# A change to a kernel

A Trainium2 kernel in Tile. Each change is traced through the code before it is run; then its result is given, and at the end why.

## The inputs

From the reference program:

~~~python
kernel_name = 'mk_seq_preln_d1_jaxref_r8_1b1e2f'
_drawn_inputs = setup_inputs
def setup_inputs(seed: int=0):
    np.random.seed(seed)
    _w = jnp.asarray
    def _L0_attn_setup():
        import jax, jax.numpy as jnp
        import numpy as np
        B, T, D = (2, 256, 128)
        H = 16
        HD = D // H
        key = jax.random.key(seed)
        ks = jax.random.split(key, 6)
        s = D ** (-0.5)
        x = jax.random.normal(ks[0], (B, T, D), dtype=jnp.float32)
        Wq = jax.random.normal(ks[1], (D, D), dtype=jnp.float32) * s
        Wk = jax.random.normal(ks[2], (D, D), dtype=jnp.float32) * s
        Wv = jax.random.normal(ks[3], (D, D), dtype=jnp.float32) * s
        Wo = jax.random.normal(ks[4], (D, D), dtype=jnp.float32) * s
        bo = jnp.zeros((D,), dtype=jnp.float32)
        return {'x': x, 'Wq': Wq, 'Wk': Wk, 'Wv': Wv, 'Wo': Wo, 'bo': bo}
    _L0_attn_in = _L0_attn_setup()
    def _L0_ffn_setup():
        import jax, jax.numpy as jnp
        import numpy as np
        TEMPERATURE = 1.0
        TOPK = 2
        key = jax.random.key(seed)
        ks = jax.random.split(key, 6)
        S, B, H, F, E = (256, 4, 128, 512, 8)
        x = jax.random.normal(ks[0], (S, B, H), dtype=jnp.float32)
        gate_w = jax.random.normal(ks[1], (E, H), dtype=jnp.float32) * (1.0 / np.sqrt(H))
        w1 = jax.random.normal(ks[2], (E, H, F), dtype=jnp.float32) * (1.0 / np.sqrt(H))
        b1 = jnp.zeros((E, F), dtype=jnp.float32)
        w2 = jax.random.normal(ks[3], (E, F, H), dtype=jnp.float32) * (1.0 / np.sqrt(F))
        b2 = jnp.zeros((E, H), dtype=jnp.float32)
        return {'x': x, 'gate_w': gate_w, 'w1': w1, 'b1': b1, 'w2': w2, 'b2': b2}
    _L0_ffn_in = _L0_ffn_setup()
    _d = {'L0_attn_x': _L0_attn_in['x'], 'L0_attn_Wq': _L0_attn_in['Wq'], 'L0_attn_Wk': _L0_attn_in['Wk'], 'L0_attn_Wv': _L0_attn_in['Wv'], 'L0_attn_Wo': _L0_attn_in['Wo'], 'L0_attn_bo': _L0_attn_in['bo'], 'L0_ffn_gate_w': _L0_ffn_in['gate_w'], 'L0_ffn_w1': _L0_ffn_in['w1'], 'L0_ffn_b1': _L0_ffn_in['b1'], 'L0_ffn_w2': _L0_ffn_in['w2'], 'L0_ffn_b2': _L0_ffn_in['b2']}
    _x0 = _d['L0_attn_x']
    _d['L0_attn_x'] = jax.random.normal(jax.random.fold_in(jax.random.key(seed), 1), (8, 512, 128), dtype=_x0.dtype)
    del _x0
    return _d
def setup_inputs(seed=0):
    import zlib
    import numpy as np
    out = dict(_drawn_inputs(seed))
    spreads = {'L0_attn_bo': (0.0, 0.1), 'L0_ffn_b1': (0.0, 0.274), 'L0_ffn_b2': (0.0, 0.1)}
    factors = {}
    for name, (base, spread) in spreads.items():
        noise = np.random.default_rng([zlib.crc32(name.encode()), seed]).standard_normal(out[name].shape)
        drawn = base * np.exp(spread * noise) if base else spread * noise
        out[name] = jnp.asarray(drawn.astype(out[name].dtype))
    for name, factor in factors.items():
        out[name] = (out[name] * factor).astype(out[name].dtype)
    return out
~~~

## The kernel

This version passes the check below. Parts that the changes do not touch are left out, as marked.

~~~python
from contextlib import ExitStack
import concourse.bass as bass
import concourse.tile as tile
from concourse import mybir
from concourse.bass import ts
from concourse.masks import make_identity, make_causal_mask
from concourse._compat import with_exitstack
F32 = mybir.dt.float32
I32 = mybir.dt.int32
BF16 = mybir.dt.bfloat16
AF = mybir.ActivationFunctionType
ALU = mybir.AluOpType
AX = mybir.AxisListType
PSUM = bass.MemoryType.PSUM
DRAM = bass.MemoryType.DRAM
P = 128
EPS = 1e-5
NEG = -1e30
@with_exitstack
def preln_attn_moe(ctx: ExitStack, tc: tile.TileContext, x, wq, wk, wv, wo, bo,
                   gate_w, w1, b1, w2, b2, out):
    nc = tc.nc
    V = nc.vector
    B, T, D = x.shape
    E, _, F = w1.shape
    H, HD = 16, 8
    NT = T // P
    G, HG = 4, 4
    NP = H // 2
    FC = F // P
    SCALE = HD ** -0.5
    KS = 72
    LEAD = 0.55
    WARM = 40
    XB = 4
    S_UNITS = (
# ... lines 37 to 40 left out
    T_UNITS = (
# ... lines 42 to 45 left out
    GROUPS = ((0, 1, 2, 3), (4, 5, 6), (7,))
    def tiles_of(n):
        return (2 * n * T + E * (P - 1)) // P
    MAXT = max(tiles_of(len(g)) for g in GROUPS)
    WROW = F + FC
    const = ctx.enter_context(tc.tile_pool(name="const", bufs=1))
    work = ctx.enter_context(tc.tile_pool(name="work", bufs=2))
    small = ctx.enter_context(tc.tile_pool(name="small", bufs=2))
    dram = ctx.enter_context(tc.tile_pool(name="dram", bufs=2, space=DRAM))
    slots = ctx.enter_context(tc.tile_pool(name="slots", bufs=1, space=DRAM))
    ps_sc = ctx.enter_context(tc.tile_pool(name="ps_sc", bufs=4, space=PSUM))
    ps_mm = ctx.enter_context(tc.tile_pool(name="ps_mm", bufs=3, space=PSUM))
    ps_o = ctx.enter_context(tc.tile_pool(name="ps_o", bufs=1, space=PSUM))
    def load_x(b):
        t = const.tile([P, NT, D], F32, tag=f"x{b}", name=f"x_{b}")
        nc.sync.dma_start(out=t, in_=x[b].rearrange("(c p) d -> p c d", p=P))
        return t
    xt = {0: load_x(0)}
    def load_w(w, name):
        t = const.tile([P, D], F32, tag=name, name=name)
        nc.sync.dma_start(out=t, in_=w)
        return t
    wq_sb, wk_sb = load_w(wq, "wq_sb"), load_w(wk, "wk_sb")
    wv_sb, wo_sb = load_w(wv, "wv_sb"), load_w(wo, "wo_sb")
    bo_sb = const.tile([P, D], F32, tag="bo", name="bo_sb")
    nc.sync.dma_start(out=bo_sb, in_=bo.partition_broadcast(P))
    xt[1] = load_x(1)
    ident = const.tile([P, P], F32, tag="ident", name="ident")
    make_identity(nc, ident)
    ident_bf = const.tile([P, P], BF16, tag="identbf", name="ident_bf")
    nc.vector.tensor_copy(ident_bf, ident)
    mask = const.tile([P, P], F32, tag="mask", name="mask")
    make_causal_mask(nc, mask, mask_val=NEG)
    mask_bf = const.tile([P, 2, P], BF16, tag="maskbf", name="mask_bf")
    for k in range(2):
        nc.vector.tensor_copy(mask_bf[:, k, :], mask)
    mhalf = const.tile([P, NT], F32, tag="mhalf", name="mhalf")
    nc.gpsimd.memset(mhalf, -0.5)
    ones = const.tile([P, E], F32, tag="ones", name="ones")
    nc.vector.memset(ones, 1.0)
    rev = const.tile([P, NT, E], F32, tag="rev", name="rev")
    VC = HD + 1
    q2_buf, k2_buf, va_buf, pm_buf = [], [], [], []
    ones_bf = const.tile([P, P], BF16, tag="onesbf", name="ones_bf")
    nc.gpsimd.memset(ones_bf, 1.0)
    zeros = const.tile([P, P], F32, tag="zeros", name="zeros")
    nc.gpsimd.memset(zeros, 0.0)
    def packed_buffers(k):
        q2 = const.tile([P, H, T], BF16, tag=f"q2{k}", name=f"q2{k}")
        k2 = const.tile([P, H, T], BF16, tag=f"k2{k}", name=f"k2{k}")
        nc.sync.dma_start(out=k2[KS : KS + 2], in_=ones_bf)
        q2_buf.append(q2)
        k2_buf.append(k2)
        va = const.tile([P, NT, H, VC], F32, tag=f"va{k}", name=f"va{k}")
        nc.gpsimd.memset(va[:, :, :, HD:], 1.0)
        va_buf.append(va)
        pm = const.tile([P, HG, 4, 4], F32, tag=f"pm{k}", name=f"pm{k}")
        nc.gpsimd.memset(pm, NEG)
        pm_buf.append(pm)
    packed_buffers(0)
    def mm_tile(name):
        return ps_mm.tile([P, T], F32, tag="mm", name=name)
    lower_bf = const.tile([P, P], BF16, tag="lowerbf", name="lower_bf")
    number = const.tile([1, MAXT, E], F32, tag="number", name="number")
    gwT = const.tile([P, E], F32, tag="gwT", name="gwT")
    b1T = const.tile([P, E, FC], F32, tag="b1T", name="b1T")
    wrows = slots.tile([E, P, WROW], F32, tag="wrows", name="wrows")
    w2_sb = const.tile([P, FC * E * D], F32, tag="w2", name="w2_sb")
    b2_sb = const.tile([3, E * D], BF16, tag="b2", name="b2_sb")
    xs, ys = [], []
    for k, g in enumerate(GROUPS):
        n = tiles_of(len(g))
        xs.append(slots.tile([n * P, D], F32, tag=f"xs{k}", name=f"xs{k}"))
        ys.append(slots.tile([n * P, D], F32, tag=f"ys{k}", name=f"ys{k}"))
    def setup():
        yield -0.95
        packed_buffers(1)
        yield -0.5
        nc.gpsimd.memset(lower_bf, 1.0)
        nc.gpsimd.affine_select(
            out=lower_bf, in_=lower_bf, pattern=[[1, P]], compare_op=ALU.is_gt,
            fill=0.0, base=0, channel_multiplier=-1,
        )
        nc.gpsimd.iota(
            number, pattern=[[1, MAXT], [0, E]], base=0, channel_multiplier=0,
            allow_small_or_imprecise_dtypes=True,
        )
        for e in range(E):
            nc.gpsimd.memset(rev[:, :, e : e + 1], float(E - e))
        gw_raw = const.tile([E, D], F32, tag="gwraw", name="gw_raw")
        nc.sync.dma_start(out=gw_raw, in_=gate_w)
        b1_raw = const.tile([E * FC, P], F32, tag="b1raw", name="b1_raw")
        nc.sync.dma_start(out=b1_raw, in_=b1.rearrange("e (c f) -> (e c) f", f=P))
        b2_raw = const.tile([E, D], F32, tag="b2raw", name="b2_raw")
        nc.sync.dma_start(out=b2_raw, in_=b2)
        yield 0.4
        for dst, src, n in ((gwT, gw_raw, E), (b1T, b1_raw, E * FC)):
            pt = mm_tile(f"setup_{dst.name}")
            nc.tensor.transpose(pt[:, :n], src, ident[:n, :n])
            nc.vector.tensor_copy(
                dst if n == E else dst.rearrange("p e c -> p (e c)"), pt[:, :n]
            )
        yield 0.5
        nc.sync.dma_start(
            out=wrows[:, :, F:].rearrange("e p c -> p e c"), in_=b1T
        )
        left = b2_raw
        for l in range(3):
            part = const.tile([E, D], BF16, tag=f"b2p{l}", name=f"b2p{l}")
            V.tensor_copy(part, left)
            nc.sync.dma_start(out=b2_sb[l : l + 1], in_=part)
            if l < 2:
                rest = const.tile([E, D], F32, tag=f"b2r{l}", name=f"b2r{l}")
                V.tensor_tensor(rest, left, part, ALU.subtract)
                left = rest
        pieces = []
        for e in range(E):
            pieces.append((wrows[e, :, 0:F], w1[e]))
            pieces.append((
                w2_sb.rearrange("p (c e h) -> p c e h", c=FC, e=E)[:, :, e],
                w2[e].rearrange("(c p) h -> p c h", p=P),
            ))
        for k in range(len(GROUPS)):
            n = xs[k].shape[0] // P
            for c in range(0, n, 4):
                m = min(4, n - c)
                pieces.append((
                    xs[k].rearrange("(c p) d -> p c d", p=P)[:, c : c + m],
                    zeros.unsqueeze(1).to_broadcast([P, m, D]),
                ))
        for n, (dst, src) in enumerate(pieces):
            yield 0.6 + 0.085 * n
            nc.sync.dma_start(out=dst, in_=src)
    def layernorm_T(src, name, t):
        stats = small.tile([P, NT, 6], F32, tag="stats", name=f"stats_{name}")
        mv = small.tile([P, NT, 2], F32, tag="mv", name=f"mv_{name}")
        for c in range(NT):
            nc.vector.bn_stats(stats[:, c, :], src[:, c, :])
            nc.vector.bn_aggr(mv[:, c, :], stats[:, c, :])
        rstd = small.tile([P, NT], F32, tag="rstd", name=f"rstd_{name}")
        ve = small.tile([P, NT], F32, tag="ve", name=f"ve_{name}")
        nc.vector.tensor_scalar(ve, mv[:, :, 1], EPS, None, ALU.add)
        nc.gpsimd.tensor_tensor(rstd, ve, mhalf, ALU.pow)
        yield t[0]
        xn = work.tile(
            [P, NT, D], F32, tag=f"xn{name[0]}", name=f"xn_{name}",
            bufs=1 if name[0] == "a" else XB,
        )
        for c in range(NT):
            nc.vector.tensor_scalar(
                xn[:, c, :], src[:, c, :], mv[:, c, 0:1], rstd[:, c : c + 1],
                ALU.subtract, ALU.mult,
            )
        yield t[1]
        pt = mm_tile(f"xnTp_{name}")
        for c in range(NT):
            nc.tensor.transpose(pt[:, ts(c, P)], xn[:, c, :], ident)
        xnT = work.tile([P, T], F32, tag=f"xnT{name[0]}", name=f"xnT_{name}", bufs=1)
        nc.scalar.copy(xnT, pt)
        return xn, xnT
    packed, shifted, attended, added = set(), set(), set(), set()
    def project():
        by_fours = []
        for n, w in (("wq4", wq_sb), ("wk4", wk_sb)):
            w4 = const.tile([P, D], F32, tag=n, name=n)
# ... lines 211 to 213 left out
            )
            by_fours.append(w4)
        for b in range(B):
            yield b - 1.8
            if 0 < b < B - 1:
                xt[b + 1] = load_x(b + 1)
            yield b - 1.60
            _, xnT = yield from layernorm_T(xt[b], f"a{b}", (b - 1.49, b - 1.42))
            yield b - 1.36
            if b == 0:
                q_parts = slots.tile([G, 5, HD, HG, T], BF16, tag="qparts", name="qparts_0")
                k_parts = slots.tile([G, 3, HD, HG, T], BF16, tag="kparts", name="kparts_0")
            else:
                q_parts = dram.tile([5, HD, H, T], BF16, tag="qparts", name=f"qparts_{b}")
                k_parts = dram.tile([3, HD, H, T], BF16, tag="kparts", name=f"kparts_{b}")
            part, rest, pq = {}, {}, {}
            def dense(s, w):
                pq[s] = mm_tile(f"pq_{b}_{s}")
                if b == 0:
                    w = by_fours[s]
                nc.tensor.matmul(pq[s], lhsT=w, rhs=xnT, start=True, stop=True)
                part[s] = work.tile([P, 3, T], BF16, tag="part", name=f"part_{b}_{s}")
                nc.scalar.copy(part[s][:, 0, :], pq[s])
            def first_rest(s):
                rest[s] = work.tile([P, T], F32, tag="rest", name=f"rest_{b}_{s}")
                nc.vector.tensor_tensor(rest[s], pq[s], part[s][:, 0, :], ALU.subtract)
            def last_parts(s):
                nc.scalar.copy(part[s][:, 1, :], rest[s])
                (nc.vector if b == 0 and s == 1 else nc.gpsimd).tensor_tensor(
                    part[s][:, 2, :], rest[s], part[s][:, 1, :], ALU.subtract
                )
            queue = (nc.sync, nc.scalar if b == 0 else nc.sync)
            def to_dram(s, dst, places):
                for c, place in places:
                    queue[s].dma_start(
                        out=dst[place].rearrange("d h t -> h d t"),
                        in_=part[s][:, c, :],
                    )
            def all_to_dram(s, dst, g):
                for m, at in ((3, 0), (2, 3))[: 2 - s]:
                    queue[s].dma_start(
                        out=dst[g, at : at + m].rearrange("c d h t -> (d h) c t"),
                        in_=part[s][ts(g, HG * HD), 0:m, :],
                    )
            def pack(s, g=None):
                dst, src = ((q2_buf, q_parts), (k2_buf, k_parts))[s]
                n = slice(0, H) if g is None else slice(HG * g, HG * g + HG)
                for r in range(3):
                    o = r if s == 0 else 0
                    queue[s].dma_start(
                        out=dst[b % 2][24 * r : 24 * r + 24, n],
                        in_=(src if g is None else src[g])[o : o + 3].rearrange(
                            "c d h t -> (c d) h t"
                        ),
                    )
# ... lines 269 to 322 left out
    def shifts():
        late = []
        def transposed(b, g, nh):
            pt = mm_tile(f"nmTp_{b}_{g}").bitcast(BF16)
            nc.tensor.transpose(
                pt[:32, :P], nh.rearrange("p l n u t -> p (l n u t)"), ident_bf
            )
            nmT = small.tile([32, P], BF16, tag="nmT", name=f"nmT_{b}_{g}")
            nc.scalar.copy(nmT, pt[:32, :P])
            late.append(lambda: rows(b, g, nmT))
        def rows(b, g, nmT):
            for l in range(2):
                (nc.scalar if b == 0 else nc.sync).dma_start(
                    out=q2_buf[b % 2][KS + l : KS + l + 1, HG * g : HG * g + HG],
                    in_=nmT[16 * l : 16 * l + 16],
                )
            shifted.add((b, g, 2))
        for b in range(B):
            for g in range(G):
# ... lines 342 to 346 left out
                for pr in range(2):
                    n = 2 * g + pr
                    for i, unit in enumerate(S_UNITS):
                        yield t0 + (3 * pr + i) / 24
                        for v, bank in enumerate(unit):
                            ps = ps_sc.tile(
# ... lines 353 to 381 left out
                nm = small.tile([P, 2, 2, NT], F32, tag="nm", name=f"nm_{b}_{g}")
# ... lines 383 to 388 left out
                nh = small.tile([P, 2, 2, 2, NT], BF16, tag="nh", name=f"nh_{b}_{g}")
# ... lines 390 to 397 left out
    def in_order(ins):
        for last in (selects[0], indirect[0]):
            if last is not None:
                tc.add_manual_dep(
                    ins.ins, last.ins.name,
                    mybir.DependencyInfo(
                        mybir.DependencyClass.NoSync, mybir.DependencyReason.DATA
                    ),
                    reason="what GpSimd was given before goes first",
                )
        indirect[0] = ins
    def attend():
        products, late, on = [], [], {}
        po = ps_o.tile([P, T], F32, tag="po", name="po")
        V.memset(po, 0.0)
        def go_on():
            ready = late[:1]
            del late[:1]
            if products:
                products.pop(0)()
            for step in ready:
                step()
        def at_cols(pt, unit, u, at, W):
            v = u if len(unit) == 2 else 0
            return pt[:, v, at : at + W]
        def product(b, g, pts, unit, first, last):
            va = va_buf[b % 2]
            for j in sorted({j for bank in unit for _, j, _ in bank}):
                W = T - j * P
# ... lines 427 to 438 left out
            if last:
                ob = work.tile([P, T], F32, tag="ob", name=f"ob_{b}_{g}", bufs=1)
# ... lines 441 to 444 left out
        def divide(b, ob, g):
            if g == 0:
                on[b] = work.tile([P, NT, D], F32, tag="on", name=f"on_{b}", bufs=1)
# ... lines 448 to 451 left out
            rd = small.tile([P, NT * HG], F32, tag="rd", name=f"rd_{b}_{g}")
# ... lines 453 to 463 left out
        def out_T(b):
            pt = mm_tile(f"oTp_{b}")
            for t in range(NT):
                nc.tensor.transpose(pt[:, ts(t, P)], on[b][:, t, :], ident)
            oT = work.tile([P, T], F32, tag="oT", name=f"oT_{b}", bufs=1)
            nc.scalar.copy(oT, pt)
            late.append(lambda: out_project(b, oT))
        def out_project(b, oT):
            pp = mm_tile(f"pp_{b}")
            for t in range(NT):
                nc.tensor.matmul(
                    pp[:, ts(t, P)], lhsT=oT[:, ts(t, P)], rhs=wo_sb, start=True,
                    stop=True,
                )
            nc.vector.tensor_tensor(
                xt[b], pp.rearrange("p (c d) -> p c d", c=NT), xt[b], ALU.add
            )
        for b in range(B):
            for g in range(G):
# ... lines 483 to 485 left out
                for i, unit in enumerate(T_UNITS):
                    pts = []
                    for pr in range(2):
                        yield b + g / G + (2 * i + pr + 0.5) / 24
                        n = 2 * g + pr
                        pt = work.tile(
                            [P, 2, T], F32, tag="pt", name=f"pt_{b}_{n}_{i}", bufs=6
                        )
                        for v, bank in enumerate(unit):
                            ps = ps_sc.tile(
# ... lines 496 to 525 left out
    gate = const.tile([P, B, 2, NT], F32, tag="gate", name="gate")
    pick = const.tile([P, B, 2, NT * E], F32, tag="pick", name="pick")
    rank = const.tile([P, B, NT * E], F32, tag="rank", name="rank")
    xn2, carry, slot, owner, begin, scatters = {}, {}, {}, {}, {}, {}
    def route():
        for b in range(B):
            group = next(g for g in GROUPS if b in g)
            now = [b + 1.24]
            def soon(step=0.03 if b == B - 1 else 0.035):
                now[0] += step
                return now[0]
# ... lines 537 to 547 left out
            def t8(tag, dtype=F32):
                return small.tile([P, NT, E], dtype, tag=tag, name=f"{tag}_{b}", bufs=1)
            def t1(tag):
                return small.tile([P, NT], F32, tag=tag, name=f"{tag}_{b}", bufs=1)
            def wide(a):
                return a.unsqueeze(2).to_broadcast([P, NT, E])
# ... lines 554 to 587 left out
            before = small.tile([P, NT + 1, E], BF16, tag="before", name=f"before_{b}")
# ... lines 589 to 612 left out
    def dispatch(k, soon):
        group = GROUPS[k]
        b0, n = group[0], len(group)
        nt = tiles_of(n)
        pc = mm_tile(f"pc_{k}")
        nc.tensor.matmul(
            pc[:, :E], lhsT=ones_bf, rhs=carry[group[-1]], start=True, stop=True
        )
        def row(tag, dtype=F32):
            return small.tile([P, E], dtype, tag=tag, name=f"{tag}_{k}", bufs=1)
        up = row("up", I32)
        V.tensor_scalar(up, pc[:, :E], float(P - 1), None, ALU.add)
        V.tensor_scalar(up, up, 7, None, ALU.arith_shift_right)
        tiles = row("tiles")
        V.tensor_copy(tiles, up)
        ends = row("ends")
        V.tensor_tensor_scan(ends, ones, tiles, 0.0, ALU.mult, ALU.add)
        first = row("first")
        V.tensor_tensor(first, ends, tiles, ALU.subtract)
        V.tensor_scalar(first, first, float(P), None, ALU.mult)
        at = small.tile([P, n * NT, E], F32, tag="at", name=f"at_{k}", bufs=1)
        V.tensor_tensor(
            at, rank[:, b0 : b0 + n, :].rearrange("p b (c e) -> p (b c) e", e=E),
            first.unsqueeze(1).to_broadcast([P, n * NT, E]), ALU.add,
        )
        slot[k] = small.tile([P, 2, n * NT], I32, tag="slot", name=f"slot_{k}", bufs=len(GROUPS))
        yield soon()
        for j in range(2):
            mine = small.tile(
                [P, n * NT, E], F32, tag="mine", name=f"mine_{k}_{j}", bufs=1
            )
            V.tensor_tensor(
                mine.rearrange("p (b c) e -> p b (c e)", b=n),
                at.rearrange("p (b c) e -> p b (c e)", b=n),
                pick[:, b0 : b0 + n, j, :], ALU.mult,
            )
            place = small.tile(
                [P, n * NT], F32, tag="place", name=f"place_{k}_{j}", bufs=1
            )
            V.tensor_reduce(place, mine, AX.X, ALU.add)
            V.tensor_copy(slot[k][:, j, :], place)
        yield soon()
        past = small.tile([1, nt, E], F32, tag="past", name=f"past_{k}", bufs=1)
        V.tensor_tensor(
            past, ends[0:1].unsqueeze(1).to_broadcast([1, nt, E]), number[:, :nt, :],
            ALU.is_le,
        )
        own = small.tile([1, nt], F32, tag="own", name=f"own_{k}", bufs=1)
        V.tensor_reduce(own, past, AX.X, ALU.add)
        owner[k] = small.tile([1, nt], I32, tag="owner", name=f"owner_{k}", bufs=len(GROUPS))
        V.tensor_scalar(owner[k], own, float(E - 1), None, ALU.min)
        begin[k] = small.tile([1, nt], I32, tag="begin", name=f"begin_{k}", bufs=len(GROUPS))
        V.tensor_scalar(begin[k], own, float(E - 1), float(D), ALU.min, ALU.mult)
        t = soon((0.09, 0.044, 0.037)[k])
        lanes.append([t, 100 + k, scatter(k, t)])
    def scatter(k, t):
        b0, n = GROUPS[k][0], len(GROUPS[k])
        sent = []
        for i in range(n * NT):
            if i > 0:
                t += (0.09, 0.044, 0.037)[k]
                yield t
            for j in range(2):
                ins = nc.gpsimd.indirect_dma_start(
                    out=xs[k],
                    out_offset=bass.IndirectOffsetOnAxis(
                        ap=slot[k][:, j, i : i + 1], axis=0
                    ),
                    in_=xn2[b0 + i // NT][:, i % NT, :], in_offset=None,
                )
                in_order(ins)
                for other in sent:
                    tc.declare_no_dep(
                        ins.ins, other, reason="every token and choice has its own slot"
                    )
                sent.append(ins.ins)
        scatters[k] = sent
    tiled = set()
    def when(k, i):
        t0, pace = TILES_AT[k]
        return t0 + pace * i
    def experts():
        tiles = [(k, i) for k, g in enumerate(GROUPS) for i in range(tiles_of(len(g)))]
        wt, yo, at, xg = {}, {}, {}, {}
        spare_q = q2_buf[0].rearrange("p h t -> p (h t)").bitcast(F32)
        spare_k = k2_buf[0].rearrange("p h t -> p (h t)").bitcast(F32)
        WTS, XGS = H * T // 2 // WROW, H * T // 2 // (4 * D)
        fetched = [0, 0]
        def ahead(k):
            return 3 if k == 0 else WTS - 1
        def behind(k):
            return 1 if k == 0 else 2
        def fetch_to(n):
            while fetched[0] < min(n, len(tiles)):
                k, i = tiles[fetched[0]]
                if k not in owner:
                    return
                e = nc.sync.value_load(owner[k][0:1, i : i + 1], min_val=0, max_val=E - 1)
                if k == 0:
                    wt[k, i] = work.tile(
                        [P, WROW], F32, tag="wt", name=f"wt_{k}_{i}", bufs=4
                    )
                else:
                    wt[k, i] = spare_q[:, ts(fetched[1] % WTS, WROW)]
                    fetched[1] += 1
                fetched[0] += 1
                nc.sync.dma_start(
                    out=wt[k, i],
                    in_=wrows[bass.ds(e, 1)].rearrange("o p w -> p (o w)"),
                )
        def quad(k, i):
            first = i - i % 4
            return first, min(4, tiles_of(len(GROUPS[k])) - first)
        def rows(first, m):
            return slice(first * P, (first + m) * P)
        def second(k, i, hT):
            first, m = quad(k, i)
            if i == first:
                yo[k, first] = work.tile([P, 4, D], F32, tag="yo", name=f"yo_{k}_{i}")
            py = mm_tile(f"py_{k}_{i}")[:, :D]
            nc.tensor.matmul(
                py, lhsT=ones_bf[0:3, :], rhs=b2_sb[:, bass.ds(at[k, i], D)],
                start=True, stop=False,
            )
            for c in range(FC):
                nc.tensor.matmul(
                    py, lhsT=hT[:, c, :], rhs=w2_sb[:, bass.ds(at[k, i] + c * E * D, D)],
                    start=False, stop=(c == FC - 1),
                )
            if k == 0:
                nc.vector.tensor_copy(yo[k, first][:, i - first, :], py)
            else:
                nc.scalar.copy(yo[k, first][:, i - first, :], py)
        def store(k, i):
            first, m = quad(k, i)
            if i == first + m - 1:
                nc.sync.dma_start(
                    out=ys[k][rows(first, m)].rearrange("(a p) h -> p a h", p=P),
                    in_=yo[k, first][:, :m, :],
                )
                if i == tiles_of(len(GROUPS[k])) - 1:
                    tiled.add(k)
        def gather(k, i):
            first, m = quad(k, i)
            if k == 0:
                t = work.tile([P, 4, D], F32, tag="xg", name=f"xg_{k}_{i}")
            else:
                q = len([a for a in xg if a[0] > 0]) % XGS
                t = spare_k[:, ts(q, 4 * D)].rearrange("p (a d) -> p a d", a=4)
            xg[k, i] = t
            ins = nc.sync.dma_start(
                out=t[:, :m, :],
                in_=xs[k][rows(first, m)].rearrange("(a p) d -> p a d", p=P),
            )
            for other in scatters[k]:
                tc.add_manual_dep(
                    ins.ins, other.name,
                    mybir.DependencyInfo(
                        mybir.DependencyClass.Sync, mybir.DependencyReason.DATA
                    ),
                    reason="rows of any scatter may stand here",
                )
        def transposed(k, i):
            first, m = quad(k, i)
            _, found = nc.values_load_multi_w_load_instructions(
                begin[k][0:1, first : first + m], engines=[mybir.EngineType.PE],
                min_val=0, max_val=(E - 1) * D,
                skip_runtime_bounds_check_because="a count, and its maximum is clamped",
            )
            for j in range(m):
                at[k, first + j] = found[j]
            pt = mm_tile(f"xgTp_{k}_{i}")
            for j in range(m):
                nc.tensor.transpose(pt[:, ts(j, P)], xg[k, i][:, j, :], ident)
            t = work.tile([P, T], F32, tag="xgT", name=f"xgT_{k}_{i}")
            nc.scalar.copy(t[:, : m * P], pt[:, : m * P])
            return t
        quads = [(k, i) for k, i in tiles if quad(k, i)[0] == i]
        yield when(0, 0)
        fetch_to(3)
        gather(0, 0)
        yield when(0, 0.8)
        nxt = transposed(0, 0)
        late = []
        for n, (k, i) in enumerate(tiles):
            first, m = quad(k, i)
            if i == first:
                xgT = nxt
                q = quads.index((k, i))
                follow = quads[q + 1 : q + 2 + (k > 0)]
            yield when(k, i + 1)
            if k == 0:
                ph = mm_tile(f"ph_{k}_{i}")
                hT = work.tile([P, FC, P], F32, tag="hT", name=f"hT_{k}_{i}")
            else:
                ph = ps_sc.tile([P, T], F32, tag="sc", name=f"ph_{k}_{i}")
                hT = work.tile([P, 2, T], F32, tag="pt", name=f"hT_{k}_{i}", bufs=6)
                hT = hT[:, 0, :].rearrange("p (c t) -> p c t", c=FC)
            for c in range(FC):
                nc.tensor.matmul(
                    ph[:, ts(c, P)], lhsT=wt[k, i][:, ts(c, P)],
                    rhs=xgT[:, ts(i - first, P)], start=True, stop=True,
                )
            for c in range(FC):
                bias = wt[k, i][:, F + c : F + c + 1]
                if k > 0 or n % 2 == 0:
                    nc.scalar.activation(hT[:, c, :], ph[:, ts(c, P)], AF.Relu, bias=bias)
                else:
                    nc.vector.tensor_scalar(
                        hT[:, c, :], ph[:, ts(c, P)], bias, 0.0, ALU.add, ALU.max
                    )
            yield when(k, i + 1.4)
            ready = late[: max(0, len(late) + 1 - behind(k))]
            del late[: len(ready)]
            for part in ready:
                second(*part)
            yield when(k, i + 1.7)
            for part in ready:
                store(*part[:2])
            late.append((k, i, hT))
            fetch_to(n + 1 + ahead(k))
            if follow:
                if i == first:
                    for at_quad in follow:
                        if at_quad not in xg:
                            gather(*at_quad)
                if i == first + min(2, m - 1):
                    nxt = transposed(*follow[0])
        for part in late:
            yield when(k, i + 2)
            second(*part)
            yield when(k, i + 2.2)
            store(*part[:2])
    def sums():
        pending, done = [], []
        YS = 5
        got = [0]
        def add_up(left):
            while done and done[0][0] <= 0:
                _, b, c, n = done.pop(0)
                nc.sync.dma_start(
                    out=out[b].rearrange("(c p) d -> p c d", p=P)[:, c : c + n],
                    in_=xt[b][:, c : c + n],
                )
            for d in done:
                d[0] -= 1
            while len(pending) > left:
                y, b, j, c = pending.pop(0)
                V.scalar_tensor_tensor(
                    xt[b][:, c, :], y, gate[:, b, j, c : c + 1], xt[b][:, c, :],
                    ALU.mult, ALU.add,
                )
                n = NT // 2 if b == B - 1 else NT
                if (c + 1) % n == 0 and j == 1:
                    done.append([0, b, c + 1 - n, n])
        t = 0
        for k, group in enumerate(GROUPS):
            t = max(t, when(k, tiles_of(len(group)) + 4))
            for s, b in enumerate(group):
                yield t
                assert k in tiled
                for c in range(NT):
                    yield t
                    add_up(3)
                    for j in range(2):
                        y = q2_buf[1].rearrange("p h t -> p (h t)").bitcast(F32)[:, ts(got[0] % YS, D)]
                        got[0] += 1
                        ins = nc.gpsimd.indirect_dma_start(
                            out=y, out_offset=None, in_=ys[k],
                            in_offset=bass.IndirectOffsetOnAxis(
                                ap=slot[k][:, j, s * NT + c : s * NT + c + 1], axis=0
                            ),
                        )
                        in_order(ins)
                        pending.append((y, b, j, c))
                    t += 0.045 if k == 0 else 0.032
        for left in (2, 0, 0):
            yield t
            add_up(left)
            t += 0.035
    TILES_AT = ((6.35, 0.05), (8.35, 0.03), (9.29, 0.03))
    ORDERED = {
        mybir.EngineType.PE, mybir.EngineType.Activation, mybir.EngineType.DVE,
        mybir.EngineType.SP,
    }
    lanes = []
    with tc.manual_schedule(engines=ORDERED):
        for gen in (setup(), project(), shifts(), attend(), route(), experts(), sums()):
            lanes.append([next(gen), len(lanes), gen])
        while lanes:
            lane = min(lanes)
            try:
                lane[0] = max(lane[0], next(lane[2]))
            except StopIteration:
                lanes.remove(lane)
_INS = ['L0_attn_x', 'L0_attn_Wq', 'L0_attn_Wk', 'L0_attn_Wv', 'L0_attn_Wo', 'L0_attn_bo',
        'L0_ffn_gate_w', 'L0_ffn_w1', 'L0_ffn_b1', 'L0_ffn_w2', 'L0_ffn_b2']
_OUTS = [((8, 512, 128), 'float32')]
def kernel(**inputs):
    import numpy as _np
    import concourse.bacc as _bacc
    import concourse.tile as _tile
    from concourse import mybir as _mybir
    from concourse.bass_utils import run_bass_kernel_spmd as _run
    nc = _bacc.Bacc("TRN2", target_bir_lowering=False, num_devices=1)
    arrays, args = {}, []
    for name in _INS:
        a = _np.ascontiguousarray(inputs[name])
        arrays[f"in_{name}_dram"] = a
        args.append(nc.dram_tensor(f"in_{name}_dram", a.shape, _mybir.dt.from_np(a.dtype), kind="ExternalInput").ap())
    for i, (shape, dtype) in enumerate(_OUTS):
        dt = _mybir.dt.from_np(_np.dtype(dtype))
        args.append(nc.dram_tensor(f"out_{i}_dram", shape, dt, kind="ExternalOutput").ap())
# ... lines 926 to 930 left out
~~~

## The check

Each version is built for the chip and then run in the instruction-level simulator with its race detector on. The run must end, and the outputs must be finite and agree with the reference within bounds. A version can fail by a data race, a semaphore race, a deadlock, NaN or inf, wrong values, a read of memory that it has not written, or a refusal by the build. The simulator fills memory that was never written with NaN and refuses most reads of bytes that still belong to an earlier tile. Tile gives a tile its slot at its first write; tiles of one tag take their slots in the order in which the code first writes them, while other ready work may be reordered; a deadlock over slots is found when the kernel is built. The race detector takes semaphore waits and drains, with what follows from them, as order. Queue order serves between TensorE's matmuls and transposes, except in the row-tile case below; on another engine it does not order a compute instruction's write after an earlier compute instruction's read, whatever the distance. It also counts as data races, when nothing orders them, two engines on one PSUM bank and 32-partition quadrant, reads included; two matmuls from different row tiles of one tiling mode into one bank and quadrant; and two Pool instructions in which different Q7 cores both read or both write the same 16 partitions, the cores being counted from each operand's start partition. A wait on an engine's compute instruction covers its earlier compute instructions. Most reads of SBUF or PSUM bytes last written under another tensor's name are refused, padding included.

## Change 1, to the kernel above

~~~diff
--- before.py
+++ after.py
@@ -48,6 +48,8 @@
         return (2 * n * T + E * (P - 1)) // P
     MAXT = max(tiles_of(len(g)) for g in GROUPS)
     WROW = F + FC
+    XROW = D + 2
+    NTOK = max(len(g) for g in GROUPS) * T
     const = ctx.enter_context(tc.tile_pool(name="const", bufs=1))
     work = ctx.enter_context(tc.tile_pool(name="work", bufs=2))
     small = ctx.enter_context(tc.tile_pool(name="small", bufs=2))
@@ -88,8 +90,10 @@
     q2_buf, k2_buf, va_buf, pm_buf = [], [], [], []
     ones_bf = const.tile([P, P], BF16, tag="onesbf", name="ones_bf")
     nc.gpsimd.memset(ones_bf, 1.0)
-    zeros = const.tile([P, P], F32, tag="zeros", name="zeros")
-    nc.gpsimd.memset(zeros, 0.0)
+    empty = const.tile([P, XROW], F32, tag="empty", name="empty")
+    nc.gpsimd.memset(empty[:, :D], 0.0)
+    nc.gpsimd.memset(empty[:, D : D + 1], -1.0)
+    nc.gpsimd.memset(empty[:, D + 1 :], float(NTOK))
     def packed_buffers(k):
         q2 = const.tile([P, H, T], BF16, tag=f"q2{k}", name=f"q2{k}")
         k2 = const.tile([P, H, T], BF16, tag=f"k2{k}", name=f"k2{k}")
@@ -107,6 +111,8 @@
         return ps_mm.tile([P, T], F32, tag="mm", name=name)
     lower_bf = const.tile([P, P], BF16, tag="lowerbf", name="lower_bf")
     number = const.tile([1, MAXT, E], F32, tag="number", name="number")
+    slot_no = const.tile([P, MAXT], F32, tag="slotno", name="slot_no")
+    token = const.tile([P, NT], F32, tag="token", name="token")
     gwT = const.tile([P, E], F32, tag="gwT", name="gwT")
     b1T = const.tile([P, E, FC], F32, tag="b1T", name="b1T")
     wrows = slots.tile([E, P, WROW], F32, tag="wrows", name="wrows")
@@ -115,8 +121,8 @@
     xs, ys = [], []
     for k, g in enumerate(GROUPS):
         n = tiles_of(len(g))
-        xs.append(slots.tile([n * P, D], F32, tag=f"xs{k}", name=f"xs{k}"))
-        ys.append(slots.tile([n * P, D], F32, tag=f"ys{k}", name=f"ys{k}"))
+        xs.append(slots.tile([n * P, XROW], F32, tag=f"xs{k}", name=f"xs{k}"))
+        ys.append(slots.tile([2 * NTOK + n * P, D], F32, tag=f"ys{k}", name=f"ys{k}"))
     def setup():
         yield -0.95
         packed_buffers(1)
@@ -130,6 +136,11 @@
             number, pattern=[[1, MAXT], [0, E]], base=0, channel_multiplier=0,
             allow_small_or_imprecise_dtypes=True,
         )
+        for t in (slot_no, token):
+            nc.gpsimd.iota(
+                t, pattern=[[P, t.shape[1]]], base=0, channel_multiplier=1,
+                allow_small_or_imprecise_dtypes=True,
+            )
         for e in range(E):
             nc.gpsimd.memset(rev[:, :, e : e + 1], float(E - e))
         gw_raw = const.tile([E, D], F32, tag="gwraw", name="gw_raw")
@@ -171,7 +182,7 @@
                 m = min(4, n - c)
                 pieces.append((
                     xs[k].rearrange("(c p) d -> p c d", p=P)[:, c : c + m],
-                    zeros.unsqueeze(1).to_broadcast([P, m, D]),
+                    empty.unsqueeze(1).to_broadcast([P, m, XROW]),
                 ))
         for n, (dst, src) in enumerate(pieces):
             yield 0.6 + 0.085 * n
@@ -188,18 +199,18 @@
         nc.gpsimd.tensor_tensor(rstd, ve, mhalf, ALU.pow)
         yield t[0]
         xn = work.tile(
-            [P, NT, D], F32, tag=f"xn{name[0]}", name=f"xn_{name}",
+            [P, NT, D if name[0] == "a" else XROW], F32, tag=f"xn{name[0]}", name=f"xn_{name}",
             bufs=1 if name[0] == "a" else XB,
         )
         for c in range(NT):
             nc.vector.tensor_scalar(
-                xn[:, c, :], src[:, c, :], mv[:, c, 0:1], rstd[:, c : c + 1],
+                xn[:, c, :D], src[:, c, :], mv[:, c, 0:1], rstd[:, c : c + 1],
                 ALU.subtract, ALU.mult,
             )
         yield t[1]
         pt = mm_tile(f"xnTp_{name}")
         for c in range(NT):
-            nc.tensor.transpose(pt[:, ts(c, P)], xn[:, c, :], ident)
+            nc.tensor.transpose(pt[:, ts(c, P)], xn[:, c, :D], ident)
         xnT = work.tile([P, T], F32, tag=f"xnT{name[0]}", name=f"xnT_{name}", bufs=1)
         nc.scalar.copy(xnT, pt)
         return xn, xnT
@@ -651,6 +662,10 @@
             )
             V.tensor_reduce(place, mine, AX.X, ALU.add)
             V.tensor_copy(slot[k][:, j, :], place)
+            if j == 0:
+                for s, b in enumerate(group):
+                    V.tensor_copy(xn2[b][:, :, D], place[:, ts(s, NT)])
+                    V.tensor_scalar(xn2[b][:, :, D + 1], token, float(s * T), None, ALU.add)
         yield soon()
         past = small.tile([1, nt, E], F32, tag="past", name=f"past_{k}", bufs=1)
         V.tensor_tensor(
@@ -687,16 +702,16 @@
                     )
                 sent.append(ins.ins)
         scatters[k] = sent
-    tiled = set()
+    tiled = {}
     def when(k, i):
         t0, pace = TILES_AT[k]
         return t0 + pace * i
     def experts():
         tiles = [(k, i) for k, g in enumerate(GROUPS) for i in range(tiles_of(len(g)))]
-        wt, yo, at, xg = {}, {}, {}, {}
+        wt, yo, at, xg, to = {}, {}, {}, {}, {}
         spare_q = q2_buf[0].rearrange("p h t -> p (h t)").bitcast(F32)
         spare_k = k2_buf[0].rearrange("p h t -> p (h t)").bitcast(F32)
-        WTS, XGS = H * T // 2 // WROW, H * T // 2 // (4 * D)
+        WTS, XGS = H * T // 2 // WROW, H * T // 2 // (4 * XROW)
         fetched = [0, 0]
         def ahead(k):
             return 3 if k == 0 else WTS - 1
@@ -743,22 +758,51 @@
                 nc.vector.tensor_copy(yo[k, first][:, i - first, :], py)
             else:
                 nc.scalar.copy(yo[k, first][:, i - first, :], py)
+        sent = {k: [] for k in range(len(GROUPS))}
         def store(k, i):
             first, m = quad(k, i)
-            if i == first + m - 1:
-                nc.sync.dma_start(
-                    out=ys[k][rows(first, m)].rearrange("(a p) h -> p a h", p=P),
-                    in_=yo[k, first][:, :m, :],
-                )
-                if i == tiles_of(len(GROUPS[k])) - 1:
-                    tiled.add(k)
+            if i == first:
+                x = xg[k, first]
+                other = small.tile([P, 4], F32, tag="other", name=f"other_{k}_{i}")
+                V.tensor_tensor(
+                    other[:, :m], x[:, :m, D], slot_no[:, first : first + m],
+                    ALU.not_equal,
+                )
+                goal = small.tile([P, 4], F32, tag="goal", name=f"goal_{k}_{i}")
+                V.scalar_tensor_tensor(
+                    goal[:, :m], other[:, :m], float(NTOK), x[:, :m, D + 1],
+                    ALU.mult, ALU.add,
+                )
+                gap = small.tile([P, 4], F32, tag="gap", name=f"gap_{k}_{i}")
+                V.scalar_tensor_tensor(
+                    gap[:, :m], x[:, :m, D], 0.0, slot_no[:, first : first + m],
+                    ALU.is_lt, ALU.mult,
+                )
+                V.tensor_tensor(goal[:, :m], goal[:, :m], gap[:, :m], ALU.add)
+                to[k, first] = small.tile([P, 4], I32, tag="to", name=f"to_{k}_{i}", bufs=3)
+                V.tensor_copy(to[k, first][:, :m], goal[:, :m])
+            ins = nc.gpsimd.indirect_dma_start(
+                out=ys[k],
+                out_offset=bass.IndirectOffsetOnAxis(
+                    ap=to[k, first][:, i - first : i - first + 1], axis=0
+                ),
+                in_=yo[k, first][:, i - first, :], in_offset=None,
+            )
+            in_order(ins)
+            for other in sent[k]:
+                tc.declare_no_dep(
+                    ins.ins, other, reason="every slot has its own row, or one nobody reads"
+                )
+            sent[k].append(ins.ins)
+            if i == tiles_of(len(GROUPS[k])) - 1:
+                tiled[k] = sent[k]
         def gather(k, i):
             first, m = quad(k, i)
             if k == 0:
-                t = work.tile([P, 4, D], F32, tag="xg", name=f"xg_{k}_{i}")
+                t = work.tile([P, 4, XROW], F32, tag="xg", name=f"xg_{k}_{i}")
             else:
                 q = len([a for a in xg if a[0] > 0]) % XGS
-                t = spare_k[:, ts(q, 4 * D)].rearrange("p (a d) -> p a d", a=4)
+                t = spare_k[:, ts(q, 4 * XROW)].rearrange("p (a d) -> p a d", a=4)
             xg[k, i] = t
             ins = nc.sync.dma_start(
                 out=t[:, :m, :],
@@ -783,12 +827,12 @@
                 at[k, first + j] = found[j]
             pt = mm_tile(f"xgTp_{k}_{i}")
             for j in range(m):
-                nc.tensor.transpose(pt[:, ts(j, P)], xg[k, i][:, j, :], ident)
+                nc.tensor.transpose(pt[:, ts(j, P)], xg[k, i][:, j, :D], ident)
             t = work.tile([P, T], F32, tag="xgT", name=f"xgT_{k}_{i}")
             nc.scalar.copy(t[:, : m * P], pt[:, : m * P])
             return t
         quads = [(k, i) for k, i in tiles if quad(k, i)[0] == i]
-        yield when(0, 0)
+        yield when(0, -4)
         fetch_to(3)
         gather(0, 0)
         yield when(0, 0.8)
@@ -844,52 +888,51 @@
             yield when(k, i + 2.2)
             store(*part[:2])
     def sums():
-        pending, done = [], []
-        YS = 5
-        got = [0]
-        def add_up(left):
-            while done and done[0][0] <= 0:
-                _, b, c, n = done.pop(0)
+        t, done = 0, []
+        def store(left):
+            while len(done) > left:
+                b, c, n = done.pop(0)
                 nc.sync.dma_start(
                     out=out[b].rearrange("(c p) d -> p c d", p=P)[:, c : c + n],
                     in_=xt[b][:, c : c + n],
                 )
-            for d in done:
-                d[0] -= 1
-            while len(pending) > left:
-                y, b, j, c = pending.pop(0)
-                V.scalar_tensor_tensor(
-                    xt[b][:, c, :], y, gate[:, b, j, c : c + 1], xt[b][:, c, :],
-                    ALU.mult, ALU.add,
-                )
-                n = NT // 2 if b == B - 1 else NT
-                if (c + 1) % n == 0 and j == 1:
-                    done.append([0, b, c + 1 - n, n])
-        t = 0
         for k, group in enumerate(GROUPS):
-            t = max(t, when(k, tiles_of(len(group)) + 4))
+            last = k == len(GROUPS) - 1
+            t = max(t, when(k, tiles_of(len(group)) + (4 if last else 7)))
             for s, b in enumerate(group):
                 yield t
-                assert k in tiled
+                spare = q2_buf[1].rearrange("p h t -> p (h t)").bitcast(F32)
+                y = spare[:, ts(b % 4, 2 * NT * D)].rearrange(
+                    "p (j c d) -> p j c d", j=2, c=NT
+                )
+                for j in range(2):
+                    ins = (nc.scalar if last and j else nc.sync).dma_start(
+                        out=y[:, j],
+                        in_=ys[k][j * NTOK + s * T : j * NTOK + (s + 1) * T].rearrange(
+                            "(c p) d -> p c d", p=P
+                        ),
+                    )
+                    for other in tiled[k]:
+                        tc.add_manual_dep(
+                            ins.ins, other.name,
+                            mybir.DependencyInfo(
+                                mybir.DependencyClass.Sync, mybir.DependencyReason.DATA
+                            ),
+                            reason="a row may come from any tile",
+                        )
                 for c in range(NT):
+                    t += 0.05
                     yield t
-                    add_up(3)
                     for j in range(2):
-                        y = q2_buf[1].rearrange("p h t -> p (h t)").bitcast(F32)[:, ts(got[0] % YS, D)]
-                        got[0] += 1
-                        ins = nc.gpsimd.indirect_dma_start(
-                            out=y, out_offset=None, in_=ys[k],
-                            in_offset=bass.IndirectOffsetOnAxis(
-                                ap=slot[k][:, j, s * NT + c : s * NT + c + 1], axis=0
-                            ),
+                        V.scalar_tensor_tensor(
+                            xt[b][:, c, :], y[:, j, c, :], gate[:, b, j, c : c + 1],
+                            xt[b][:, c, :], ALU.mult, ALU.add,
                         )
-                        in_order(ins)
-                        pending.append((y, b, j, c))
-                    t += 0.045 if k == 0 else 0.032
-        for left in (2, 0, 0):
-            yield t
-            add_up(left)
-            t += 0.035
+                    store(0)
+                    n = NT // 2 if b == B - 1 else NT
+                    if (c + 1) % n == 0:
+                        done.append((b, c + 1 - n, n))
+        store(0)
     TILES_AT = ((6.35, 0.05), (8.35, 0.03), (9.29, 0.03))
     ORDERED = {
         mybir.EngineType.PE, mybir.EngineType.Activation, mybir.EngineType.DVE,
~~~

### Trace

1. Hunks in order.
- `XROW = 130`, `NTOK = 2048`.
- `zeros` becomes `empty` [128,130]: zeros, -1, 2048.
- New const tiles `slot_no` [128,39] and `token` [128,4], filled by `iota`.
- `xs` rows are 130 wide; `ys[k]` has 4096 + n·128 rows.
- The `xs` fill broadcasts `empty`.
- The MoE `xn` is 130 wide; the norm and transpose use `:D`.
- `dispatch` writes columns 128 and 129 of `xn2[b]`.
- `XGS` uses `XROW`.
- `store` computes `other`, `goal`, `gap`, `to`, then scatters `yo` into `ys[k]` on GpSimd.
- `xg` is 130 wide, and `spare_k` pieces are 520 words.
- The first yield of `experts` moves from `when(0, 0)` to `when(0, -4)`.
- `sums` uses plain loads of `ys` into `q2_buf[1]`, with manual Sync dependencies.

2. Counts. `tiles_of(4)` = (4096+1016)//128 = 39, `tiles_of(3)` = 4088//128 = 31, `tiles_of(1)` = 2040//128 = 15. `XGS` = 4096//520 = 7. `spare` holds 4096 fp32, and four pieces of 2·4·128 = 1024 fill it exactly. SBUF growth is tens of bytes per tile, plus `slot_no` at 156 B. The total cannot be formed, since lines are left out.

3. Index values. `slot_no[p,i]` = 128i+p and `token[p,c]` = 128c+p, which matches the layout `(c p) d -> p c d`. Column 128 carries the token's first-choice slot, and column 129 carries s·512 + token.
- First-choice row: `other` = 0, `gap` = 0, goal = token, in 0..n·512−1.
- Second-choice row: the slot differs, so goal = 2048 + token.
- Empty row: `other` = 1, so 2048 + 2048 = 4096, and `gap` = (−1<0)·slot gives 4096 + slot, below 4096 + n·128.

All goals are unique and in bounds; the Trainium skill, DMA: Bandwidth & Descriptors, demands that a scatter's indices be unique within one DMA. `sums` reads rows `j*NTOK + s*T` onward, each written by exactly one slot. All values are exact in fp32.

4. Are the new bytes written before they are read? The three memsets cover all 130 columns of `empty`. They write disjoint columns from start partition 0, so each core keeps its own 16 partitions. `xn2[b]` columns 128 and 129 are written in `dispatch` at j = 0, before `scatter` is appended to `lanes`. `XB` = 4 keeps a whole group alive. The operands are fp32 SBUF tiles on VectorE, all starting at partition 0.

5. Does the moved yield precede the end of `scatter(0)`? `gather(0, 0)` reads `scatters[0]`, which is set only by the last line of `scatter`: `scatters[k] = sent`. The yield was 6.35 and is now 6.35 − 0.2 = 6.15. For b = 3, `now` starts at 4.24. `scatter` makes 15 steps of 0.09, 1.35 in all. The printed `soon` calls in `dispatch` add 0.035·2 + 0.09 = 0.16, so the end lies at 5.75 plus whatever `route` adds. The deciding lines of `route` are left out. The margin of 0.40 allows eleven further steps of 0.035. The printed lines show no failure here.

6. Does `sums` find `tiled[k]`? For k = 0 it starts at `when(0, 46)` = 8.65. Tile 38 of group 0 is stored in the trip (1,0). There `late` holds one entry and `behind(1)` = 2, so none is ready. It is stored at trip (1,1), time 8.35 + 0.03·2.7 = 8.43, which is earlier than 8.65. For k = 1, four batches add 0.8, giving t = 9.45, against `when(1, 38)` = 9.49. Tile 30 is stored by trip (2,1) at 9.37. For k = 2, t = 10.09, after the last store at 9.29 + 0.03·17.2 ≈ 9.81. The key exists every time.

7. Does `xg` for k = 0 survive until the new read in `store`? For k = 0, `follow` is one quad. Program order:
- `gather(0,0)`, slot A.
- Trip 0: nothing ready; `gather(0,4)`, slot B.
- Trip 1: `store(0,0)` reads A.
- Trip 2: `transposed(0,4)` reads B.
- Trip 4: `gather(0,8)` needs A, whose readers were all traced by trip 1.
- Trip 5: `store(0,4)` reads B, and `gather(0,12)` comes at trip 8.

The release precedes the need in program order on every quad. At trip 36, `gather(1,0)` goes to `spare_k` and takes no slot.

8. Pieces of `spare_k`. At the first trip of quad q, quads up to q+2 are gathered. `store(k, first)` comes two trips later. Seven pieces rotate, and group 1 takes 0..6, then 0 again for its eighth quad (1,28), gathered at trip 20, long after `store(1,0)` at trip 2. At trip (1,24), `follow` includes (2,0), at 8.35 + 0.03·25.7 = 9.12, on an unchanged clock. These are ordinary accesses of `k2_buf[0]` that Tile tracks.

9. Tags `to` and `yo`. `to` has three slots and is read by the four scatters of its quad, all traced before the next quad's write. `yo` has two slots. Quad q+2's first copy needs the slot of quad q, whose scatters were traced at least four trips earlier. `other`, `goal` and `gap` live on VectorE alone.

10. Can `in_order` close a cycle? It adds edges only from a later-traced GpSimd instruction to earlier ones. The four manually ordered engines follow trace order too. Stores of group 0 (6.5 to 8.4) interleave with `scatter(1)`, which depends on earlier-traced `dispatch` work. Every edge points backwards, so these edges close no cycle among themselves. The writer of `selects[0]` is left out.

11. Are accesses to `ys[k]` ordered? `declare_no_dep` removes order among the stores, whose rows are disjoint by step 3. Each load in `sums` has a Sync edge on every entry of `tiled[k]`, the full list `sent[k]`. The name `other` in `store` is rebound by the loop only after its use as a tile. The loads cover only written rows. The unwritten rows of `ys[1]` and `ys[2]` are never read. The removed gathers took with them their tracked wait on the stores, and the manual edges make the new loads wait for every store.

12. Reuse of `y`. b = 0..3 take pieces 0..3, and b = 4 retakes piece 0 after the traced `scalar_tensor_tensor` reads, a tracked write after read. `q2_buf[1]` last serves attention for b = 7, traced up to about 7.98 by the printed yields and so before 8.65. `store(0)` emits `out[b]` after its sums: `done` receives (b,0,4) at c = 3, and the next call flushes it. For b = 7, (7,0,2) leaves at c = 2 and (7,2,2) at the final call.

13. Weighing. The indices, slots and clocks hold on the printed lines. The riskiest new access is the load of `ys[k]` after some forty unordered scatters, closed by `for other in tiled[k]: tc.add_manual_dep(... Sync ...)`. Remaining doubts, by order of meeting, are the timing of `scatters[0]` against 6.15, SBUF space, and the build's handling of many more indirect DMAs exempted from mutual order. None is shown to fail. The forecast is a pass.

Verdict before the run: it passes the check (chance of passing: 66 in 100).

### Result

The version passed the check. It also gave the right result on a Trainium2 chip.

## Why change 1 passed

A near version failed with a data race:

~~~text
RaceCondition: Single-core race (core 0)
WRITE(ys0_134) without proper synchronization with prior op WRITE(ys0_134) that updates DMASW0_49 to 96, but this WRITE only waited on DMASW0_49 >= 80. Both are SDMA packets (numbered per (queue, engine) ring, over the whole run, in the order their producers registered them): prior is packets on SWDGE queue 0 (qPoolDynamic) engines 0,1,2,3,4,5,6,7,8,9,10,11,12,13,14,15 (#40 on engine 0); current is packets on SWDGE queue 0 (qPoolDynamic) engines 0,1,2,3,4,5,6,7,8,9,10,11,12,13,14,15 (#44 on engine 0): the two DMAs spray these bytes over their engines differently (or the simulator does not know [cut]
[cut]
~~~

From that version to this one:

~~~diff
--- before.py
+++ after.py
@@ -123,5 +123,5 @@
         n = tiles_of(len(g))
         xs.append(slots.tile([n * P, XROW], F32, tag=f"xs{k}", name=f"xs{k}"))
-        ys.append(slots.tile([2 * NTOK + 1, D], F32, tag=f"ys{k}", name=f"ys{k}"))
+        ys.append(slots.tile([2 * NTOK + n * P, D], F32, tag=f"ys{k}", name=f"ys{k}"))
     def setup():
         yield -0.95
@@ -774,4 +774,10 @@
                     ALU.mult, ALU.add,
                 )
+                gap = small.tile([P, 4], F32, tag="gap", name=f"gap_{k}_{i}")
+                V.scalar_tensor_tensor(
+                    gap[:, :m], x[:, :m, D], 0.0, slot_no[:, first : first + m],
+                    ALU.is_lt, ALU.mult,
+                )
+                V.tensor_tensor(goal[:, :m], goal[:, :m], gap[:, :m], ALU.add)
                 to[k, first] = small.tile([P, 4], I32, tag="to", name=f"to_{k}_{i}", bufs=3)
                 V.tensor_copy(to[k, first][:, :m], goal[:, :m])
~~~

The riskiest place is the set of scatters in `store`. `tc.declare_no_dep(ins.ins, other, ...)` removes the tracked waits among the writes of `ys[k]`, which is sound only while no two slots share a row. The `gap` lines ensure that. An empty slot carries -1 and 2048 from `empty`, so `goal` is 2048 + 2048 = 4096, and `ALU.is_lt, ALU.mult` adds `slot_no`. The row 4096 + slot lies inside `2 * NTOK + n * P`. Filled slots go to token or 2048 + token, one each.

The near version had no `gap` and `2 * NTOK + 1` rows, so every empty slot aimed at row 4096. Group 0 has 39·128 − 4096 = 896 empty slots, 7 tiles' worth, so they lie in at least 7 tiles. Several unordered scatters therefore wrote the same bytes. The message reports this: "WRITE(ys0_134)" against a prior "WRITE(ys0_134)" that raises `DMASW0_49` to 96, with a wait only for 80. The part shown names no row, but by the code row 4096 is the only one that two slots share.

The rule comes from the message: two DMA writes of the same bytes need a covering wait, even where nobody reads them. The Trainium skill, DMA: Bandwidth & Descriptors, adds that a scatter's indices must be unique within one DMA. No chip run of the near version is shown.

The trace in hindsight. Step 3 decided it: empty rows go to 4096 + slot, so all goals differ. Step 11 tied that to `declare_no_dep`. Step 6 has two slips that leave its conclusion standing: its sentence that tile 38 is stored in the trip (1,0) is false, as its own next sentences show (it is trip (1,1)), and the last store comes at `when(2, 14 + 2.2)` = 9.29 + 0.03·16.2 ≈ 9.78, not 9.81. Step 5 rested on left-out lines of `route`, step 10 on the unseen writer of `selects[0]`, and step 12 on the partly printed yields of `attend`. Step 2 left the space total unformed. The pass settles the three doubts of step 13: `scatters[0]` exists at 6.15, SBUF space suffices, and the build accepts the unordered indirect DMAs. The chip run gave the right result.

To carry over. When several indirect scatters into one DRAM tensor are freed from mutual order, compute the destination row of every slot, the empty ones included. A shared dump row that nobody reads still counts as a race, so check that each slot has its own row within bounds.
